# A change to a kernel

A Trainium2 kernel in raw Bass. Each change is traced through the code before it is run; then its result is given, and at the end why.

## The inputs

From the reference program:

~~~python
kernel_name = 'mk_early_fusion_d1_tok_img512_r4_66f2b7'
~~~

The reference program's inputs, by name, type and shape:

~~~text
x: float32 [32, 128, 50, 3]
txt: float32 [32, 128, 128]
L0_tok_W0: float32 [3, 64]
L0_tok_as0: float32 [4, 16]
L0_tok_ad0: float32 [4, 16]
L0_tok_bg0: float32 [64]
L0_tok_R0: float32 [3, 64]
L0_tok_g0: float32 [64]
L0_tok_b0: float32 [64]
L0_tok_W1: float32 [64, 128]
L0_tok_as1: float32 [4, 32]
L0_tok_ad1: float32 [4, 32]
L0_tok_bg1: float32 [128]
L0_tok_R1: float32 [64, 128]
L0_tok_g1: float32 [128]
L0_tok_b1: float32 [128]
L0_tok_W2: float32 [128, 64]
L0_tok_as2: float32 [4, 16]
L0_tok_ad2: float32 [4, 16]
L0_tok_bg2: float32 [64]
L0_tok_R2: float32 [128, 64]
L0_tok_g2: float32 [64]
L0_tok_b2: float32 [64]
L0_tok_fpW: float32 [3200, 128]
L0_tok_fpb: float32 [128]
L0_tok_fng: float32 [128]
L0_tok_fnb: float32 [128]
L0_tok_edge_index: int32 [2, 148]
L0_attn_w_k1: float32 [128, 128]
L0_attn_w_k2: float32 [128, 128]
L0_attn_w_v1: float32 [128, 128]
L0_attn_w_v2: float32 [128, 128]
L0_attn_w_q1: float32 [128, 128]
L0_attn_w_q2: float32 [128, 128]
L0_attn_conv_k_w: float32 [128, 1, 4]
L0_attn_conv_k_b: float32 [128]
L0_attn_conv_v_w: float32 [128, 1, 4]
L0_attn_conv_v_b: float32 [128]
L0_attn_conv_q_w: float32 [128, 1, 4]
L0_attn_conv_q_b: float32 [128]
L0_attn_gate_d_w: float32 [128, 128]
L0_attn_gate_d_b: float32 [128]
L0_attn_gate_lr_w: float32 [128, 128]
L0_attn_gate_lr_b: float32 [128]
L0_attn_gate_m_w: float32 [128, 128]
L0_attn_gate_m_b: float32 [128]
L0_attn_w_out: float32 [128, 128]
L0_attn_mem_w1: float32 [256, 128]
L0_attn_mem_w2: float32 [128, 256]
L0_attn_mom1: float32 [256, 128]
L0_attn_mom2: float32 [128, 256]
L0_ffn_router_w: float32 [8, 128]
L0_ffn_w1: float32 [8, 512, 128]
L0_ffn_b1: float32 [8, 512]
L0_ffn_w2: float32 [8, 128, 512]
L0_ffn_b2: float32 [8, 128]
~~~

## The kernel

This version passes the check below. Parts that the changes do not touch are left out, as marked.

~~~python
import numpy as np
import concourse.bass as bass
from concourse import mybir
from contextlib import ExitStack
G, J, DIN = 4096, 50, 3
HEADS = 4
F0, F1, F2 = 64, 128, 64
P = 128
GH = 2
STEPS = G // (P * GH)
J_EDGES = 2 * (J - 1) + J
CJ = 4
NCH = (J + CJ - 1) // CJ
NCOL = CJ * P
# ... lines 15 to 34 stand in the diff
def joints(c):
# ... lines 36 to 41 stand in the diff
    ctx = ExitStack()
    with ctx:
        def sb(name, shape, dt=fp32):
            return ctx.enter_context(nc.sbuf_tensor(name, shape, dt))
        def sem(name):
            return ctx.enter_context(nc.semaphore(name))
# ... lines 48 to 51 left out
        X2 = sb("X2", [P, GH, J * P])
        X2f = X2[:].rearrange("p a n -> p (a n)")
        setup_at = [0]
        def setup_const(name, dtype=fp32):
            p, n = A[name].shape
            consts[name] = X2f[0:p, setup_at[0]:setup_at[0] + n].bitcast(dtype)
            setup_at[0] += n
            return consts[name]
        W0T, abd0 = setup_const("W0T"), setup_const("abd0")
        raw0 = setup_const("raw0")
        W1T, R1T, abd1, W1 = setup_const("W1T"), setup_const("R1T"), setup_const("abd1"), const("W1")
        W2T, R2T, abd2, W2 = setup_const("W2T"), setup_const("R2T"), setup_const("abd2"), const("W2")
# ... lines 64 to 70 stand in the diff
        wq1, wq2, mw1, mw2, wout = (const(n) for n in ("wq1", "wq2", "mw1", "mw2", "wout"))
        rw, w1, w2, b2 = const("rw"), const("w1"), const("w2"), const("b2")
# ... lines 73 to 77 left out
            return vec[:, VEC[name]:VEC[name] + 1]
# ... lines 79 to 94 stand in the diff
        N4 = GH * JP * HEADS
        NS = GH * (JP + 2) * 8
        R = sb("R", [P, 2 * NS + 6 * N4])
        DX = R[:, 0:2 * NCOL].rearrange("p (a n) -> p a n", a=2)
        DR = R[:, 2 * NCOL:6 * NCOL].rearrange("p (g a n) -> p g a n", g=GH, a=2)
        TA = R[:, 6 * NCOL:8 * NCOL].rearrange("p (a n) -> p a n", a=2)
        S = R[:, 0:NS].rearrange("p (a j r) -> p a j r", a=GH, r=8)
# ... lines 102 to 105 left out
        Pt = sb("Pt", [P, 4 * CJ, 2, 3, JS * HEADS], bf16)
# ... lines 107 to 113 stand in the diff
        S2 = X1[:, 4 * NCOL:4 * NCOL + NS].rearrange("p (a j r) -> p a j r", a=GH, r=8)
        S0 = X1[:, 4 * NCOL + NS:t0].rearrange("p (a j r) -> p a j r", a=GH, r=8)
# ... lines 116 to 122 left out
        TB = sb("TB", [P, NCOL])
        def edge_scores(l):
# ... lines 125 to 133 stand in the diff
        HOT_D = SQ[0:EH, 0, 2 * J:2 * J + 2 * JP].rearrange("e (t j) -> e t j", t=2)
        CN = R[:, 2 * NCOL:2 * NCOL + J * JP // 2].bitcast(bf16).rearrange("p (j i) -> p j i", j=J)
# ... lines 136 to 141 left out
        HG = SQ[:, 0, 0:2 * P].rearrange("p (g n) -> p g n", g=GH)
# ... lines 143 to 149 stand in the diff
        RG = DX[:, 1, 0:CJ * RR // 2].bitcast(bf16).rearrange("p (q k n) -> p q k n", q=CJ, k=3)
        RP = sb("RP", [RR, NCOL], bf16)
# ... lines 152 to 169 left out
        tix = sb("tix", [P, 4, 8], u32)
# ... lines 171 to 180 stand in the diff
        seeded = sem("seeded")
# ... lines 182 to 184 left out
        sr_sb = sem("sr_sb")
        s_ps = sem("s_ps")
# ... lines 187 to 193 left out
        y_pad = sem("y_pad")
# ... lines 195 to 200 left out
        t_ok = sem("t_ok")
        z_ps = sem("z_ps")
        zs_ok = sem("zs_ok")
        sq_ok = sem("sq_ok")
        v_ps = sem("v_ps")
        vw_sb = sem("vw_sb")
# ... lines 207 to 210 left out
        r_ps = sem("r_ps")
        u_ok = sem("u_ok")
        x_ok = sem("x_ok")
# ... lines 214 to 248 left out
        en_ok = sem("en_ok")
        hot_ok = sem("hot_ok")
        cn_ps = sem("cn_ps")
        flag_ok = sem("flag_ok")
# ... lines 253 to 263 left out
        def _(sp):
# ... lines 265 to 270 left out
            def step(s, chain):
                sp.wait_ge(y_ok, s + 2)
                for gh in range(GH):
                    sp.dma_start(X0[:, gh, :, :], A["x"][s + 1, gh]).then_inc(x0_in, 16)
# ... lines 275 to 277 left out
            sp.wait_ge(flag_ok, 1)
# ... lines 279 to 286 left out
        def _(pool):
# ... lines 288 to 291 left out
            nc.gpsimd.memset(A2[:], 0.0)
            nc.gpsimd.memset(X1[:, J * P:], 0.0)
# ... lines 294 to 307 stand in the diff
                        pool.wait_ge(d_ps, s * AGG + 1)
                    o = c * NCOL
                    nc.gpsimd.tensor_tensor(DX[:, c % 2, 0:n], X1[:, o + P:o + P + n], X1[:, o:o + n],
# ... lines 311 to 317 stand in the diff
                with pool.Fori(0, STEPS) as s:
# ... lines 319 to 323 left out
        def _(pe):
# ... lines 325 to 332 left out
            mm(bank[1][:, 0:F1], W1T[:], C1[:], start=True, stop=False)
# ... lines 334 to 340 stand in the diff
            pe.wait_ge(hot_ok, 1)
# ... lines 342 to 346 left out
            pe.wait_ge(setup_sb, 2)
            def keep_warm(k, b=bV):
                for _ in range(k):
                    mm(b[:], sel1[:, 0, :], sel1[:, 0:4, :].rearrange("p j f -> p (j f)"), start=True, stop=True)
# ... lines 351 to 398 left out
            def step(s, chain):
                pe.wait_ge(y_ok, s + 2)
                pe.wait_ge(hid_sb, s * E * MT + 1)
# ... lines 402 to 408 stand in the diff
                    if l == 0:
                        pe.wait_ge(yt_sb, s * 4 + 4)
# ... lines 411 to 421 stand in the diff
                        keep_warm(32)
                        pe.wait_ge(parts_ok, s * 2 + l)
                        for k in range(4):
                            atp = bA[k // 2][k % 2][:].bitcast(bf16)
                            for t in range(2):
                                for q in range(CJ):
                                    src = Pt[:, k * CJ + q, t, :, :].rearrange("p k n -> p (k n)")
# ... lines 429 to 433 left out
                    def product_d(n):
# ... lines 435 to 437 left out
                        if k > 0:
                            pe.wait_ge(d_sb, s * AGG + k)
# ... lines 440 to 447 left out
                    def spread_alpha(n):
                        c, gh = task(l, n)
                        k, cols = a0 + n, joints(c) * P
                        if k >= 2:
                            pe.wait_ge(t_ok, s * AGG + k)
                        o = (c // JS) * NCOL
                        for sign in range(2):
# ... lines 455 to 457 left out
                            else:
                                for g in range(GH):
                                    last = mm(b[64 * g:64 * g + 64, 0:cols], sel2[:, c % JS, :],
# ... lines 461 to 478 stand in the diff
                            for g in range(GH):
                                mm(z[64 * g:64 * g + 64, 0:cols], WR2[:], X2[:, g, o:o + cols], start=True, stop=False,
                                   skip_group_check=True)
# ... lines 482 to 527 stand in the diff
                        own(n)
# ... lines 529 to 534 left out
                    for n in range(NT[l] + 2):
# ... lines 536 to 541 left out
                        if 1 <= n <= NT[l]:
                            if n - 1 >= early:
# ... lines 544 to 555 stand in the diff
                    for q in range(CJ):
                        last = nc.tensor.transpose(bank[0][:].bitcast(bf16)[0:RR, q * P:q * P + P],
                                                   RG[:, q, :, :].rearrange("p k n -> p (k n)"), identb[:])
# ... lines 559 to 574 stand in the diff
                    last = nc.tensor.transpose(bank[1][:, t * P:t * P + P], Xn[:, t, :], ident[:])
# ... lines 576 to 647 left out
            pe.wait_ge(flag_ok, 1)
# ... lines 649 to 655 left out
        @block.scalar
# ... lines 657 to 667 stand in the diff
                    with act.Fori(0, J) as jp:
                        if l == 1 and again:
                            A_(XJ[:, 0, :], X1[:, bass.ds(jp * P, P)], ACT.Copy).then_inc(g_xj, 1)
                        if l == 2 and again:
                            A_(XJ, X2[:, :, bass.ds(jp * P, P)], ACT.Copy).then_inc(g_xj, 1)
                        act.wait_ge(ge_in, ((s * 3 + l) * 2 + again) * J + jp + 1)
                        A_(GW, GW, ACT.Exp).then_inc(ge_out, 1)
                        if l and again:
# ... lines 676 to 678 left out
                            if l == 1:
                                A_(HG[:, 0, :], bank[6][:, 0:P], ACT.Copy)
                                A_(HG[:, 1, :], bank[7][:, 0:P], ACT.Copy).then_inc(g_at, 1)
                            else:
                                A_(HG[:, 0, :], bank[6][:, 0:P], ACT.Copy).then_inc(g_at, 1)
            def numerators(s, l, F):
                act.wait_ge(f_ok, s * 3 + l + 1)
                A_(F[:].rearrange("p k n -> p (k n)"), F[:].rearrange("p k n -> p (k n)"), ACT.Exp).then_inc(exp_ok, 1)
            def step(s, chain):
                for l in range(3):
                    base, a0 = T0[l], T0[l] - NCH
# ... lines 690 to 709 stand in the diff
                    if l and chain:
                        numerators(s, l, Fb)
                        for k in range(2):
                            act.wait_ge(at_ps, s * 8 + 4 * (l - 1) + k + 1)
                            A_(AT[:, 0, k, :], bA[0][k][0:AR, :].bitcast(bf16), ACT.Copy).then_inc(at_act, 1)
                    if l == 0:
                        for b in range(4):
                            act.wait_ge(yt_ps, s * 4 + b + 1)
                            n = min(4, NCH - 4 * b) * P
                            A_(YT[:, 4 * b * P:4 * b * P + n], bank[4 + b][:, 0:n], ACT.Copy).then_inc(yt_sb, 1)
                    def take_d(n):
                        c, gh = task(l, n)
                        k, cols = a0 + n, joints(c) * P
                        act.wait_ge(d_ps, s * AGG + k + 2)
                        if l == 1:
                            if n >= 2:
                                act.wait_ge(t_ok, s * AGG + k)
                            A_(DR[:, gh, c % 2, 0:cols], bD[:, 0:cols], ACT.Copy).then_inc(d_sb, 1)
                        else:
                            if n >= 3:
                                act.wait_ge(t_ok, s * AGG + k - 1)
                            A_(HS[c % 3][:, 0:cols], bD[:, 0:cols], ACT.Copy).then_inc(d_sb, 1)
                    def square(n):
# ... lines 733 to 751 stand in the diff
                        take_d(0)
                    for n in range(NT[l] + 1):
                        if l == 1 and n < NT[l] and chain:
# ... lines 755 to 769 stand in the diff
                A_(Q1, bank[2][:], ACT.Silu).then_inc(q1_sb, 1)
                act.wait_ge(q2_ps, s + 1)
                A_(QC[:, :, 3:], bank[3][:].rearrange("p (b t) -> p b t", b=GH), ACT.Copy).then_inc(q2_sb, 1)
                act.wait_ge(cv_ok, s + 1)
                A_(QD, QD, ACT.Silu, bias=v("cb")).then_inc(cs_self, 1)
                act.wait_ge(cs_self, s + 1)
                A_(QS, QD, ACT.Square).then_inc(cs_ok, 1)
                for m in range(2):
                    act.wait_ge(mh_ps, s * 2 + m + 1)
                    A_(MH[:, m, :], bank[6 - m][:], ACT.Silu).then_inc(mh_sb, 1)
                act.wait_ge(rt_ps, s + 1)
                A_(RT[:], bank[7][:], ACT.Copy).then_inc(rt_sb, 1)
# ... lines 782 to 784 left out
                A_(XT[:], bank[1][:], ACT.Copy).then_inc(xt_sb, 1)
# ... lines 786 to 788 left out
                for k in range(E * MT):
# ... lines 790 to 796 left out
                    A_(HD[:, e % 2, m, :], bank[4 + k % 4][:], ACT.Gelu,
                       bias=vec[:, FB1 + k:FB1 + k + 1]).then_inc(hid_sb, 1)
# ... lines 799 to 804 left out
            act.wait_ge(flag_ok, 1)
# ... lines 806 to 816 left out
        def _(dve):
            TT, TS, STT = nc.vector.tensor_tensor, nc.vector.tensor_scalar, nc.vector.scalar_tensor_tensor
# ... lines 819 to 823 left out
            nc.vector.tensor_copy(A0b[:].rearrange("p d r -> p (d r)"), bank[0][:, 0:24])
# ... lines 825 to 832 stand in the diff
            nc.vector.tensor_copy(EN, edges).then_inc(en_ok, 1)
# ... lines 834 to 849 left out
            nc.vector.tensor_copy(flag[:], other[:]).then_inc(flag_ok, 1)
            dve.wait_ge(setup_sb, 2)
            def step(s, chain, warm_up=False):
                per_step, first = (LINKS, LINKS_FIRST) if chain else (LINKS_ANY, LINKS_FIRST_ANY)
                links[0] = 0 if warm_up else first
                def link(ins):
                    links[0] += 1
# ... lines 857 to 869 stand in the diff
                        last = fn(lambda k: Pt[:, 0:rows16, t, k, 0:(m1 - m0) * 4],
# ... lines 871 to 965 left out
                def attend_any(s, l):
# ... lines 967 to 982 left out
                    def scores(jp):
                        for gh in range(GH):
                            TT(per_gh(GW, gh), every_joint(Sl[:, gh, jp + 1, 0:4]), order(Sl[:, gh, 1:JP + 1, 4:8]), ALU.add)
                        TS(GK, CN[:, jp, :], 0.0, NEG, ALU.is_equal, ALU.mult)
                        dve.drain()
                        STT(GW, GW, 0.2, GW, ALU.mult, ALU.max)
                        dve.drain()
                        for gh in range(GH):
                            TT(per_gh(GW, gh), per_gh(GW, gh), order(GK.unsqueeze(2).to_broadcast([P, JP, 4])), ALU.add)
                        dve.drain()
# ... lines 993 to 1035 left out
                    def group(jp1, g, fn):
                        gi = s * GROUPS + (0 if l == 1 else GROUPS1) + jp1 * ng + g
                        dve.wait_ge(g_mm, gi + 1)
                        for n in range(4 * g, min(4 * g + 4, nt)):
                            c, gh = task(l, n)
                            cols, o = joints(c) * P, c * NCOL
                            dst = X2[:, gh, o:o + cols] if l == 1 else X1[:, o:o + cols]
# ... lines 1043 to 1053 left out
                    with dve.Fori(0, J) as jp:
# ... lines 1055 to 1063 left out
                        sets(lambda part, al, re: TT(part(2), re, part(1), ALU.subtract), 8, GW, GR).then_inc(g_parts, 1)
# ... lines 1065 to 1080 left out
                if warm_up:
                    for part in range(7):
                        attend_0(s, part)
                    assert links[0] == first, links[0]
                    return
# ... lines 1086 to 1091 stand in the diff
                            attend_chain(l)
                        else:
                            attend_any(s, l)
                    def neighbours(n):
                        c, gh = task(l, n)
                        k, cols = a0 + n, joints(c) * P
# ... lines 1098 to 1104 stand in the diff
                            return
                        if l == 2:
                            dve.wait_ge(t_ok, s * AGG + k + 1)
                            dve.wait_ge(d_sb, s * AGG + a0 + min(n + 2, NCH))
# ... lines 1109 to 1114 left out
                        else:
# ... lines 1116 to 1122 stand in the diff
                        TT(ta[:, 0:cols], ap[:, 0:cols], DR[:, slot, c % 2, 0:cols], ALU.mult)
                        if c == 0:
                            nc.vector.memset(TB[:, 0:P], 0.0)
                        else:
# ... lines 1127 to 1144 stand in the diff
                    link(TT(vp, rp, RG[:, :, 0, :], ALU.subtract))
# ... lines 1146 to 1153 stand in the diff
                        last = nc.vector.bn_stats(st[:, t, :], src)
# ... lines 1155 to 1163 left out
                def row(k):
# ... lines 1165 to 1262 left out
def _layout(i):
# ... lines 1264 to 1284 left out
    rows0 = np.zeros((16, HEADS, F0 // HEADS), f)
    for h in range(HEADS):
# ... lines 1287 to 1297 stand in the diff
    chain = ((abs(apart) <= 1) & (np.arange(JP) < J)[None]).astype(f)
# ... lines 1299 to 1302 left out
        return np.eye(k, dtype=f) - f(1.0 / k)
    def twin(x):
# ... lines 1305 to 1322 stand in the diff
        for j in range(JS):
# ... lines 1324 to 1326 left out
    cols = [t["bg1"], twice(t["bg2"]), twice(t["g0"]), twice(t["b0"]), t["g1"], t["b1"], twice(t["g2"]), twice(t["b2"]),
            m["conv_q_b"]] + [m["conv_q_w"][:, 0, k] for k in range(4)]
# ... lines 1329 to 1353 left out
~~~

## The check

Each version is built for the chip and then run in the instruction-level simulator with its race detector on. The run must end, and the outputs must be finite and agree with the reference within bounds. A version can fail by a data race, a semaphore race, a deadlock, NaN or inf, wrong values, a read of memory that it has not written, or a refusal by the build. The simulator fills memory that was never written with NaN and refuses most reads of bytes that still belong to an earlier tile.

## Change 1, to the kernel above

~~~diff
--- before.py
+++ after.py
@@ -15,20 +15,26 @@
 JP = NCH * CJ
 JS = 10
 AR = 3 * JS * HEADS
-NT = [NCH, GH * NCH, NCH]
-T0 = [0, NCH, 3 * NCH]
-TASKS = 4 * NCH
-AGG = TASKS - NCH
+NG = (NCH + 3) // 4
+NT0 = 4 * (NG - 1) + J - CJ * CJ * (NG - 1)
+NT = [NT0, GH * NCH, NCH]
+T0 = [0, NT0, NT0 + GH * NCH]
+TASKS = NT0 + 3 * NCH
+AGG = 3 * NCH
+PAIRS = [(n + 1) // 2 for n in NT]
+P0 = [0, PAIRS[0], PAIRS[0] + PAIRS[1]]
+NPAIR = sum(PAIRS)
+BATCHES = [(n + 3) // 4 for n in NT]
+B0 = [0, BATCHES[0], BATCHES[0] + BATCHES[1]]
+NBATCH = sum(BATCHES)
+SQN = 6
 TOK = GH * 2 * P
 E, FF = 8, 512
 MT = FF // P
 HID = 256
 GROUPS1, GROUPS2 = (J + 1) * 7, (J + 1) * 4
 GROUPS = GROUPS1 + GROUPS2
-VR = GH * NCH
-SR = 8 * NCH
-C1S = (NCH + 1) // 2
-SR1 = C1S * GH * 8
+VR = 32
 RR = 3 * VR
 NEG = -3.0e38
 EPS = 1e-5
@@ -36,6 +42,8 @@
     return min(CJ, J - CJ * c)
 def task(l, n):
     return (n // GH, n % GH) if l == 1 else (n, None)
+def task0(n):
+    return n // 4, n % 4, CJ if n < 4 * (NG - 1) else 1
 def build(nc, A, out):
     fp32, bf16, i32, u32 = mybir.dt.float32, mybir.dt.bfloat16, mybir.dt.int32, mybir.dt.uint32
     ALU, ACT = mybir.AluOpType, mybir.ActivationFunctionType
@@ -64,7 +72,7 @@
         C1, C2, ones, ident = (const(n) for n in ("C1", "C2", "ones", "ident"))
         V1, V2 = const("V1"), const("V2")
         sel1f, sel2f = setup_const("sel1"), setup_const("sel2")
-        selr1f, selr2f = setup_const("selr1"), setup_const("selr2")
+        ohf = setup_const("oh")
         vec = const("vec")
         rows = const("rows")
         fpW = const("fpW")
@@ -79,16 +87,15 @@
         edges, iota = setup_const("edges", i32), setup_const("iota")
         chain_counts = setup_const("chain")
         A0b = sb("A0b", [P, DIN, 8])
-        A1 = sb("A1", [P, 2 * SR1 - 16])
-        A2 = sb("A2", [P, 2 * SR - 8])
+        A1 = sb("A1", [P, 16 + 16 + 16])
+        A2 = sb("A2", [P, 24 + 8 + 24])
         WR1 = sb("WR1", [P, F1])
         WR2 = sb("WR2", [P, F2])
-        W0bd = sb("W0bd", [P, CJ, P])
+        W0bd = sb("W0bd", [P, P])
         bgc = sb("bgc", [P, 2])
         sel1 = sb("sel1b", [AR, JS, P], bf16)
         sel2 = sb("sel2b", [AR, JS, F2], bf16)
-        selr1 = sb("selr1b", [RR, GH * NCH, P], bf16)
-        selr2 = sb("selr2b", [RR, NCH, P], bf16)
+        oh = sb("ohb", [RR, VR], bf16)
         identb = sb("identb", [P, P], bf16)
         X0 = sb("X0", [P, GH, J, DIN])
         dX0 = sb("dX0", [P, GH, J + 1, DIN])
@@ -107,7 +114,7 @@
         AT = sb("AT", [AR, 2, GH, 2 * CJ * P], bf16)
         NY = GH * NCH * CJ * 16
         y0 = 2 * MT * TOK + 3 * N4
-        Y = X2f[:, y0:y0 + NY].rearrange("p (c a j r) -> p c a j r", c=NCH, a=GH, r=16)
+        Y = X2f[:, y0:y0 + NY].rearrange("p (x a r) -> p x a r", a=GH, r=16)
         YT = X2f[:, y0 + NY:y0 + NY + NCH * P]
         X1 = sb("X1", [P, (J + 1) * P])
         t0 = 4 * NCOL + 2 * NS
@@ -125,9 +132,9 @@
             at = X2f[:, 2 * MT * TOK:2 * MT * TOK + 3 * N4] if l < 2 else X1[:, 0:3 * N4]
             return at.rearrange("p (k a n) -> p k a n", k=3, a=GH)
         def score_rows(l):
-            at = X2f[0:SR1, 0:2 * NCOL] if l < 2 else X1[0:SR, 4 * NCOL:6 * NCOL]
+            at = X2f[:, 0:2 * NCOL] if l < 2 else X1[:, 4 * NCOL:6 * NCOL]
             return at.rearrange("p (g n) -> p g n", g=2)
-        SQ = sb("SQ", [P, 2, NCOL])
+        SQ = sb("SQ", [P, SQN, NCOL])
         EH = J_EDGES // 2
         EN = SQ[0:EH, 1, 0:4]
         HOT_S = SQ[0:EH, 0, 0:2 * J].rearrange("e (t j) -> e t j", t=2)
@@ -143,7 +150,7 @@
         GY = X1[:, 0:GH * J * 12].rearrange("p (g j r) -> p g j r", g=GH, r=12)
         GT4 = X1[:, GH * J * 12:GH * J * 12 + J * 12].rearrange("p (j h d) -> p j h d", h=HEADS, d=DIN)
         NVR = CJ * VR
-        VW = TA[0:VR, 1, :]
+        VW = TA[:, 1, :]
         VB = TA[:, 0, 0:NVR]
         RV = TB[:, 0:NVR]
         RN = DX[:, 0, 0:NVR]
@@ -171,10 +178,42 @@
         gw = sb("gw", [P, 4, 2])
         gate, tif = LG, PB
         HD = X2f[:, 0:2 * MT * TOK].rearrange("p (a m t) -> p a m t", a=2, m=MT)
-        bank = [ctx.enter_context(nc.psum_tensor(f"bank{i}", [P, NCOL], fp32)) for i in range(8)]
+        banks = ctx.enter_context(nc.psum_tensor("bank", [P, 8, NCOL], fp32))
+        bank = [banks[:, i, :] for i in range(8)]
         bD, bV = bank[0], bank[5]
         bA = [[bank[1], bank[2]], [bank[6], bank[7]]]
         bZ = [bank[3], bank[4]]
+        bZ0 = [bank[3], bank[4], bank[6], bank[7]]
+        bR = [banks[:, 1:3, :], banks[:, 6:8, :]]
+        def score_view(l, b, gh, h):
+            if l == 1:
+                t = bank[6 + b].rearrange("p (c j i g r) -> p i c j g r", c=CJ, j=CJ, i=2, g=GH)
+            else:
+                t = bank[6 + b].rearrange("p (j c g i r) -> p c i j g r", j=CJ, c=2, g=GH, i=4)
+            return t[:, h, :, :, gh, :]
+        def joint_view(l, b, gh, h):
+            x = S[:, gh, 1 + 32 * b:33 + 32 * b if b == 0 else 49, :]
+            if l == 1:
+                return x[:, 16 * h:16 * h + 16, :].rearrange("p (c j) r -> p c j r", j=CJ)
+            return x.rearrange("p (i c j) r -> p c i j r", c=2, j=CJ)[:, h, :, :, :]
+        X1c = X1[:, 0:(NG - 1) * CJ * NCOL].rearrange("p (c x) -> p c x", x=NCOL)
+        def out0(n):
+            g, j, nc_ = task0(n)
+            if nc_ == 1:
+                return X1[:, (CJ * (NCH - 1) + j) * P:(CJ * (NCH - 1) + j + 1) * P].unsqueeze(1)
+            return X1c[:, CJ * g:CJ * g + CJ, j * P:j * P + P]
+        def pair_out(l, m):
+            if l == 0:
+                g, j, nc_ = task0(2 * m)
+                if nc_ == 1:
+                    o = (CJ * (NCH - 1) + j) * P
+                    return X1[:, o:o + 2 * P]
+                return X1c[:, CJ * g:CJ * g + CJ, j * P:j * P + 2 * P]
+            if l == 1:
+                o = m * NCOL
+                return X2[:, :, o:o + joints(m) * P]
+            o, e = 2 * m * NCOL, min(2 * (m + 1) * NCOL, J * P)
+            return X1[:, o:e]
         c_loaded = sem("c_loaded")
         setup_ps = sem("setup_ps")
         setup_sb = sem("setup_sb")
@@ -294,14 +333,13 @@
             nc.gpsimd.memset(QC[:], 0.0).then_inc(seeded, 1)
             pool.wait_ge(seeded, 1)
             pool.wait_ge(setup_sb, 2)
-            nc.gpsimd.memset(Y[:].rearrange("p c a j r -> p (c a j r)"), 1.0).then_inc(y_pad, 1)
+            nc.gpsimd.memset(Y[:].rearrange("p x a r -> p (x a r)"), 1.0).then_inc(y_pad, 1)
             def step(s, chain):
                 if chain:
                     pool.wait_ge(parts_ok, s * 2 + 1)
                 for c in range(NCH) if chain else ():
                     n = joints(c) * P
-                    last = min(NCH - 1, (CJ * c + joints(c)) // CJ)
-                    pool.wait_ge(x_ok, s * TASKS + last + 1)
+                    pool.wait_ge(x_ok, s * NPAIR + PAIRS[0])
                     if c >= 2:
                         pool.wait_ge(d_ps, s * AGG + GH * (c - 1) + 1)
                     else:
@@ -311,7 +349,7 @@
                                             ALU.subtract).then_inc(dx_ok, 1)
                 pool.wait_ge(fp_ps, s + 1)
                 nc.gpsimd.tensor_tensor(carrier[:, 0:1], mhalf[:], mhalf[:], ALU.add)
-                nc.gpsimd.memset(Y[:].rearrange("p c a j r -> p (c a j r)"), 1.0).then_inc(y_pad, 1)
+                nc.gpsimd.memset(Y[:].rearrange("p x a r -> p (x a r)"), 1.0).then_inc(y_pad, 1)
             pool.wait_ge(flag_ok, 1)
             graph = pool.value_load(flag[0:1, 0:1])
             with pool.If(graph == 0):
@@ -334,7 +372,7 @@
             mm(bank[1][:, 0:F1], R1T[:], C1[:], start=False, stop=True)
             mm(bank[2][:, 0:F2], W2T[:], C2[0:F2, 0:F2], start=True, stop=False)
             mm(bank[2][:, 0:F2], R2T[:], C2[0:F2, 0:F2], start=False, stop=True)
-            for q in range(CJ * GH):
+            for q in range(GH):
                 last = mm(bank[3][:, F0 * q:F0 * q + F0], raw0[:, P * q:P * q + P], C2[0:F0, 0:F0], start=True, stop=True)
             last.then_inc(setup_ps, 1)
             pe.wait_ge(setup_sb, 2)
@@ -402,7 +440,7 @@
                 for b in range(4):
                     for c in range(4 * b, min(4 * b + 4, NCH)):
                         last = nc.tensor.transpose(bank[4 + b][:, (c - 4 * b) * P:(c - 4 * b + 1) * P],
-                                                   Y[:, c, :, :, :].rearrange("p a j r -> p (a j r)"), ident)
+                                                   Y[:, CJ * c:CJ * c + CJ, :, :].rearrange("p x a r -> p (x a r)"), ident)
                     last.then_inc(yt_ps, 1)
                 for l in range(3):
                     base, a0 = T0[l], T0[l] - NCH
@@ -411,11 +449,9 @@
                     else:
                         pe.wait_ge(sr_sb, s * 2 + l)
                         SC = score_rows(l)
-                        nr = SR1 if l == 1 else SR
                         for b in range(2):
                             for q in range(CJ):
-                                last = nc.tensor.transpose(bank[6 + b][:, q * nr:q * nr + nr], SC[:, b, q * P:q * P + P],
-                                                           ident[0:nr, 0:nr])
+                                last = nc.tensor.transpose(bank[6 + b][:, q * P:q * P + P], SC[:, b, q * P:q * P + P], ident)
                         last.then_inc(s_ps, 1)
                     def alpha_parts():
                         pe.wait_ge(exp_ok, s * 3 + l + 1)
@@ -461,18 +497,22 @@
                                               AT[:, sign, g, o:o + cols], start=True, stop=True)
                         last.then_inc(a_ps, 1)
                     def own(n):
+                        k = base + n
+                        if l == 0:
+                            g, j, nc_ = task0(n)
+                            if n >= 4:
+                                pe.wait_ge(sq_ok, s * TASKS + k - 3)
+                            mm(bZ0[n % 4][:, 0:nc_ * P], W0bd[32 * j:32 * j + 32, :],
+                               YT[32 * j:32 * j + 32, CJ * g * P:(CJ * g + nc_) * P],
+                               start=True, stop=True).then_inc(z_ps, 1)
+                            return
                         c, gh = task(l, n)
-                        k, cols = base + n, joints(c) * P
+                        cols = joints(c) * P
                         o = c * NCOL
                         z = bZ[k % 2]
-                        if k >= 2:
-                            pe.wait_ge(zs_ok, s * TASKS + k - 1)
-                            pe.wait_ge(sq_ok, s * TASKS + k - 1)
-                        if l == 0:
-                            for j in range(joints(c)):
-                                last = mm(z[:, j * P:j * P + P], W0bd[:, j, :], YT[:, c * P:c * P + P], start=True, stop=True)
-                            last.then_inc(z_ps, 1)
-                        elif l == 1:
+                        pe.wait_ge(zs_ok, s * TASKS + k - 1)
+                        pe.wait_ge(sq_ok, s * TASKS + k - 1)
+                        if l == 1:
                             mm(z[:, 0:cols], WR1[64 * gh:64 * gh + 64, :], X1[64 * gh:64 * gh + 64, o:o + cols],
                                start=True, stop=False)
                         else:
@@ -482,46 +522,61 @@
                     def plus_neighbours(n):
                         c, gh = task(l, n)
                         k, cols = base + n, joints(c) * P
-                        pe.wait_ge(t_ok, s * AGG + k - NCH + 2)
-                        mm(bZ[k % 2][:, 0:cols], (C1 if l == 1 else C2)[:], TA[:, (k - NCH) % 2, 0:cols],
+                        pe.wait_ge(t_ok, s * AGG + k - NT0 + 2)
+                        mm(bZ[k % 2][:, 0:cols], (C1 if l == 1 else C2)[:], TA[:, (k - NT0) % 2, 0:cols],
                            start=False, stop=True, skip_group_check=(l == 2)).then_inc(z_ps, 1)
-                    def variance(n):
-                        c, gh = task(l, n)
-                        k, cols = base + n, joints(c) * P
-                        pe.wait_ge(sq_ok, s * TASKS + k + 1)
-                        row = c if gh is None else gh * NCH + c
-                        mm(bV[0:VR, 0:cols], (V1 if l == 1 else V2)[:, VR - 1 - row:2 * VR - 1 - row], SQ[:, k % 2, 0:cols],
-                           start=(n == 0), stop=(n == NT[l] - 1), skip_group_check=True).then_inc(v_ps, 1)
-                    def spread_rstd(n):
-                        c, gh = task(l, n)
-                        k, cols = base + n, joints(c) * P
-                        if n >= 4:
-                            pe.wait_ge(u_ok, s * TASKS + k - 3)
-                        sel = selr2[:, c, :] if gh is None else selr1[:, gh * NCH + c, :]
-                        mm(bA[n % 2][n // 2 % 2][:, 0:cols], sel, RP[:, 0:cols], start=True, stop=True)\
-                            .then_inc(r_ps, 1)
-                    def scores(n):
-                        c, gh = task(l, n)
-                        cols, o = joints(c) * P, c * NCOL
-                        pe.wait_ge(x_ok, s * TASKS + base + n + 1)
-                        if l == 0:
-                            w = SR1 - 16 * (c % C1S + 1)
-                            last = mm(bank[3 + c // C1S][0:SR1, 0:cols], A1[:, w:w + SR1], X1[:, o:o + cols],
-                                      start=(c % C1S == 0), stop=(c in (C1S - 1, NCH - 1)), skip_group_check=True)
-                        else:
-                            w = SR - 8 * (c + 1)
-                            last = mm(bank[3 + gh][0:SR, 0:cols], A2[:, w:w + SR], X2[:, gh, o:o + cols],
-                                      start=(c == 0), stop=(c == NCH - 1), skip_group_check=True)
-                        if n == NT[l] - 1:
+                    def width(n):
+                        return task0(n)[2] * P if l == 0 else joints(task(l, n)[0]) * P
+                    def variance(i):
+                        tasks = range(4 * i, min(4 * i + 4, NT[l]))
+                        pe.wait_ge(sq_ok, s * TASKS + base + tasks[-1] + 1)
+                        for n in tasks:
+                            q, cols = n % 4, width(n)
+                            v = V1[:, VR - 1 - i:2 * VR - 1 - i] if l == 1 else V2[:, VR - 2 - 2 * i:2 * VR - 2 - 2 * i]
+                            last = mm(bV[32 * q:32 * q + 32, 0:cols], v, SQ[:, n % SQN, 0:cols],
+                                      start=(i == 0), stop=(n + 4 >= NT[l]), skip_group_check=True)
+                        last.then_inc(v_ps, 1)
+                    def spread_rstd(m):
+                        if m >= 2:
+                            pe.wait_ge(u_ok, s * NPAIR + P0[l] + m - 1)
+                        for n in range(2 * m, min(2 * m + 2, NT[l])):
+                            q, i, cols = n % 4, n // 4, width(n)
+                            b = bR[m % 2][:, n % 2, 0:cols]
+                            if l == 1:
+                                r = VR // 4 * q + i
+                                last = mm(b, oh[:, r:r + 1].to_broadcast([RR, P]), RP[:, 0:cols], start=True, stop=True)
+                            else:
+                                r = VR // 4 * q + 2 * i
+                                for g in range(GH):
+                                    last = mm(b[64 * g:64 * g + 64, :], oh[:, r + g:r + g + 1].to_broadcast([RR, 64]),
+                                              RP[:, 0:cols], start=True, stop=True)
+                        last.then_inc(r_ps, 1)
+                    def scores(i):
+                        pe.wait_ge(x_ok, s * NPAIR + P0[l] + min(2 * i + 2, PAIRS[l]))
+                        slots = 2 if l == 0 else 4
+                        k = i % slots
+                        for n in range(4 * i, min(4 * i + 4, NT[l])):
+                            q, cols = n % 4, width(n)
+                            b = bank[3 + i // slots][32 * q:32 * q + 32, 0:cols]
+                            if l == 0:
+                                b = b.rearrange("p (c t) -> p c t", t=P)
+                                last = mm(b, A1[:, 16 - 16 * k:48 - 16 * k], out0(n), start=(k == 0), stop=(k == slots - 1),
+                                          skip_group_check=True)
+                            else:
+                                c, gh = task(l, n)
+                                o = c * NCOL
+                                last = mm(b, A2[:, 24 - 8 * k:56 - 8 * k], X2[:, gh, o:o + cols], start=(k == 0),
+                                          stop=(k == slots - 1), skip_group_check=True)
+                        if 4 * i + 4 >= NT[l]:
                             last.then_inc(sr_ps, 1)
-                    def projection(n):
-                        pe.wait_ge(x_ok, s * TASKS + base + n + 1)
-                        for j in range(CJ * n, CJ * n + joints(n)):
+                    def projection(m):
+                        pe.wait_ge(x_ok, s * NPAIR + P0[l] + m + 1)
+                        for j in range(2 * CJ * m, min(2 * CJ * (m + 1), J)):
                             for gh in range(GH):
                                 r = slice(64 * gh, 64 * gh + 64)
                                 last = mm(bank[3 + gh][:, 0:P], X1[r, j * P:j * P + P], fpW[r, j * P:j * P + P],
                                           start=(j == 0), stop=(j == J - 1))
-                        if n == NCH - 1:
+                        if m == PAIRS[l] - 1:
                             last.then_inc(fp_ps, 1)
                     early = 2 if l and chain else 0
                     for n in range(early):
@@ -544,12 +599,12 @@
                                 own(n - 1)
                             if l:
                                 plus_neighbours(n - 1)
-                        if n >= 2:
-                            variance(n - 2)
+                        if n >= 2 and ((n - 2) % 4 == 3 or n - 2 == NT[l] - 1):
+                            variance((n - 2) // 4)
                     pe.wait_ge(vw_sb, s * 3 + l + 1)
                     keep_warm(1)
                     for q in range(CJ):
-                        last = nc.tensor.transpose(bank[0][:, q * VR:q * VR + VR], VW[:, q * P:q * P + P], ident[0:VR, 0:VR])
+                        last = nc.tensor.transpose(bank[0][:, q * P:q * P + P], VW[:, q * P:q * P + P], ident)
                     last.then_inc(vt_ps, 1)
                     keep_warm(18)
                     pe.wait_ge(rg_ok, s * 3 + l + 1)
@@ -559,16 +614,15 @@
                     last.then_inc(rg_ps, 1)
                     keep_warm(4)
                     pe.wait_ge(rp_ok, s * 3 + l + 1)
-                    for n in range(NT[l] + 3):
-                        if n < NT[l]:
-                            spread_rstd(n)
-                        if n >= 3:
-                            if n == 3:
-                                keep_warm(5)
-                            if l < 2:
-                                scores(n - 3)
-                            else:
-                                projection(n - 3)
+                    for m in range(PAIRS[l] + 2):
+                        if m < PAIRS[l]:
+                            spread_rstd(m)
+                        if m == 2:
+                            keep_warm(5)
+                        if m >= 2 and l == 2:
+                            projection(m - 2)
+                        if m >= 2 and l < 2 and (m % 2 == 1 or m == PAIRS[l] + 1):
+                            scores((m - 2) // 2)
                 keep_warm(26)
                 pe.wait_ge(h_ok, s + 1)
                 for t in range(4):
@@ -657,11 +711,10 @@
         def _(act):
             A_ = nc.scalar.activation
             act.wait_ge(setup_ps, 1)
-            A_(W0bd[:].rearrange("p j f -> p (j f)"), bank[3][:], ACT.Copy)
+            A_(W0bd[:], bank[3][:, 0:P], ACT.Copy)
             A_(sel1[:].rearrange("p j f -> p (j f)"), sel1f[:], ACT.Copy)
             A_(sel2[:].rearrange("p j f -> p (j f)"), sel2f[:], ACT.Copy)
-            A_(selr1[:].rearrange("p j f -> p (j f)"), selr1f[:], ACT.Copy)
-            A_(selr2[:].rearrange("p j f -> p (j f)"), selr2f[:], ACT.Copy)
+            A_(oh[:], ohf[:], ACT.Copy)
             A_(identb[:], ident[:], ACT.Copy).then_inc(setup_sb, 1)
             def softmax_any(s, l):
                 for again in range(2):
@@ -690,20 +743,12 @@
                     if l:
                         act.wait_ge(sr_ps, s * 2 + l)
                         SC = score_rows(l)
-                        nr = SR1 if l == 1 else SR
-                        A_(SC[:, 0, :], bank[3][0:nr, :], ACT.Copy)
-                        A_(SC[:, 1, :], bank[4][0:nr, :], ACT.Copy).then_inc(sr_sb, 1)
+                        A_(SC[:, 0, :], bank[3][:], ACT.Copy)
+                        A_(SC[:, 1, :], bank[4][:], ACT.Copy).then_inc(sr_sb, 1)
                         act.wait_ge(s_ps, s * 2 + l)
                         for gh in range(GH):
-                            if l == 2:
-                                last = A_(S[:, gh, 1:JP + 1, :].rearrange("p (c q) r -> p q c r", q=CJ),
-                                          bank[6 + gh][:, 0:CJ * SR].rearrange("p (q c r) -> p q c r", q=CJ, r=8), ACT.Copy)
-                            else:
-                                for b, chunks in ((0, C1S), (1, NCH - C1S)):
-                                    j0 = 1 + CJ * C1S * b
-                                    t = bank[6 + b][:, 0:CJ * SR1].rearrange("p (q c g r) -> p q c g r", q=CJ, c=C1S, g=GH)
-                                    last = A_(S[:, gh, j0:j0 + CJ * chunks, :].rearrange("p (c q) r -> p q c r", q=CJ),
-                                              t[:, :, 0:chunks, gh, :], ACT.Copy)
+                            for h in range(2):
+                                last = A_(joint_view(l, 0, gh, h), score_view(l, 0, gh, h), ACT.Copy)
                         last.then_inc(s_sb, 1)
                     if l and not chain:
                         softmax_any(s, l)
@@ -733,19 +778,22 @@
                         c, gh = task(l, n)
                         k, cols = base + n, joints(c) * P
                         act.wait_ge(z_ps, s * TASKS + k + 1)
-                        if k >= 2:
-                            act.wait_ge(v_ps, s * TASKS + k - 1)
-                        bias = bgc[:, l - 1:l] if l else 0.0
+                        if n >= SQN:
+                            act.wait_ge(v_ps, s * NBATCH + B0[l] + (n - SQN) // 4 + 1)
+                        bias = bgc[:, l - 1:l]
                         o = c * NCOL
                         dst = X2[:, gh, o:o + cols] if l == 1 else X1[:, o:o + cols]
                         A_(dst, bZ[k % 2][:, 0:cols], ACT.Identity, bias=bias).then_inc(zs_ok, 1)
-                        A_(SQ[:, k % 2, 0:cols], bZ[k % 2][:, 0:cols], ACT.Square, bias=bias).then_inc(sq_ok, 1)
-                    def gelu(n):
-                        c, gh = task(l, n)
-                        k, cols = base + n, joints(c) * P
-                        o = c * NCOL
-                        act.wait_ge(u_ok, s * TASKS + k + 1)
-                        dst = X2[:, gh, o:o + cols] if l == 1 else X1[:, o:o + cols]
+                        A_(SQ[:, n % SQN, 0:cols], bZ[k % 2][:, 0:cols], ACT.Square, bias=bias).then_inc(sq_ok, 1)
+                    def square_0(n):
+                        cols = task0(n)[2] * P
+                        act.wait_ge(zs_ok, s * TASKS + n + 1)
+                        if n >= SQN:
+                            act.wait_ge(v_ps, s * NBATCH + (n - SQN) // 4 + 1)
+                        A_(SQ[:, n % SQN, 0:cols], bZ0[n % 4][:, 0:cols], ACT.Square).then_inc(sq_ok, 1)
+                    def gelu(m):
+                        act.wait_ge(u_ok, s * NPAIR + P0[l] + m + 1)
+                        dst = pair_out(l, m)
                         A_(dst, dst, ACT.Gelu, bias=v(f"b{l}"), scale=v(f"g{l}"))\
                             .then_inc(x_ok, 1)
                     if l == 2 and chain:
@@ -755,15 +803,17 @@
                             take_d(n)
                         if l == 2 and n + 1 < NT[l] and chain:
                             take_d(n + 1)
-                        if 1 <= n <= NT[l]:
+                        if 1 <= n <= NT[l] and l:
                             square(n - 1)
-                    act.wait_ge(v_ps, s * TASKS + base + NT[l])
-                    A_(VW, bV[0:VR, :], ACT.Copy).then_inc(vw_sb, 1)
+                        if 1 <= n <= NT[l] and l == 0:
+                            square_0(n - 1)
+                    act.wait_ge(v_ps, s * NBATCH + B0[l] + BATCHES[l])
+                    A_(VW, bV[:], ACT.Copy).then_inc(vw_sb, 1)
                     A_(carrier[:, 2:3], mhalf[:], ACT.Gelu)
                     act.wait_ge(rg_ps, s * 3 + l + 1)
                     A_(RP[:], bank[0][0:RR, 0:NCOL // 2].bitcast(bf16), ACT.Copy).then_inc(rp_ok, 1)
-                    for n in range(NT[l]):
-                        gelu(n)
+                    for m in range(PAIRS[l]):
+                        gelu(m)
                 act.wait_ge(xt_ps, s * 2 + 1)
                 A_(XT[:], bank[1][:], ACT.Copy).then_inc(xt_sb, 1)
                 act.wait_ge(q1_ps, s + 1)
@@ -825,8 +875,8 @@
             dve.wait_ge(seeded, 1)
             for gh in range(GH):
                 r = slice(64 * gh, 64 * gh + 64)
-                nc.vector.tensor_copy(A1[r, SR1 - 16 + 8 * gh:SR1 - 8 + 8 * gh], bank[0][r, 32:40])
-            nc.vector.tensor_copy(A2[:, SR - 8:SR], bank[0][:, 40:48])
+                nc.vector.tensor_copy(A1[r, 16 + 8 * gh:24 + 8 * gh], bank[0][r, 32:40])
+            nc.vector.tensor_copy(A2[:, 24:32], bank[0][:, 40:48])
             nc.vector.tensor_copy(bgc[:], bank[0][:, 48:50])
             nc.vector.tensor_copy(WR1[:], bank[1][:, 0:F1])
             nc.vector.tensor_copy(WR2[:], bank[2][:, 0:F2]).then_inc(setup_sb, 1)
@@ -857,13 +907,8 @@
                     ins.then_inc(dve_link, 1)
                     dve.wait_ge(dve_link, s * per_step + links[0])
                 def write_y(gh, heads12):
-                    for c0, c1 in ((0, NCH - 1), (NCH - 1, NCH)):
-                        a, b = CJ * c0, min(CJ * c1, J)
-                        w4 = (b - a) // (c1 - c0)
-                        for r0, src in ((0, heads12[:, a:b, :]), (12, X0[:, gh, a:b, :])):
-                            n = src.shape[2]
-                            last = nc.vector.tensor_copy(Y[:, c0:c1, gh, 0:w4, r0:r0 + n],
-                                                         src.rearrange("p (c j) r -> p c j r", j=w4))
+                    nc.vector.tensor_copy(Y[:, 0:J, gh, 0:12], heads12)
+                    last = nc.vector.tensor_copy(Y[:, 0:J, gh, 12:15], X0[:, gh, :, :])
                     return last
                 def sets(fn, rows16, *tensors):
                     for t, (m0, m1) in enumerate(((0, JS), (JS, NCH))):
@@ -1086,6 +1131,13 @@
                 for l in range(3):
                     base, a0 = T0[l], T0[l] - NCH
                     if l:
+                        dve.wait_ge(s_ps, s * 2 + l)
+                        for gh in range(GH):
+                            for h in range(1 if l == 1 else 2):
+                                t = score_view(l, 1, gh, h)
+                                nc.vector.tensor_copy(joint_view(l, 1, gh, h), t[:, 0:4 if l == 1 else 2, :, :])
+                            t = score_view(l, 1, gh, 1 if l == 1 else 0)
+                            nc.vector.tensor_copy(S[:, gh, 49:J + 1, :], t[:, 0 if l == 1 else 2, 0:J - 48, :])
                         dve.wait_ge(s_sb, s * 2 + l)
                         pad_scores(S)
                         if chain:
@@ -1098,7 +1150,7 @@
                         slot = gh or 0
                         if not chain:
                             if k >= 2:
-                                dve.wait_ge(z_ps, s * TASKS + NCH + k - 1)
+                                dve.wait_ge(z_ps, s * TASKS + NT0 + k - 1)
                             o = c * NCOL
                             dst = X2[:, gh, o:o + cols] if l == 1 else X1[:, o:o + cols]
                             nc.vector.tensor_copy(TA[:, k % 2, 0:cols], dst).then_inc(t_ok, 1)
@@ -1116,7 +1168,7 @@
                             dve.wait_ge(d_sb, s * AGG + k + 1)
                         dve.wait_ge(a_ps, s * AGG + k + 1)
                         if k >= 2:
-                            dve.wait_ge(z_ps, s * TASKS + NCH + k - 1)
+                            dve.wait_ge(z_ps, s * TASKS + NT0 + k - 1)
                         dve.wait_ge(t_ok, s * AGG + k + 1)
                         ap, am = bA[k % 2]
                         ta = TA[:, k % 2, :]
@@ -1127,18 +1179,35 @@
                             TT(TB[:, 0:P], am[:, 0:P], DR[:, slot, (c - 1) % 2, NCOL - P:NCOL], ALU.mult)
                         link(TT(TB[:, P:cols], am[:, P:cols], DR[:, slot, c % 2, 0:cols - P], ALU.mult))
                         TT(ta[:, 0:cols], ta[:, 0:cols], TB[:, 0:cols], ALU.subtract).then_inc(t_ok, 1)
-                    def normalise(n):
-                        c, gh = task(l, n)
-                        k, cols = base + n, joints(c) * P
-                        o = c * NCOL
-                        dve.wait_ge(r_ps, s * TASKS + k + 1)
-                        dst = X2[:, gh, o:o + cols] if l == 1 else X1[:, o:o + cols]
-                        TT(dst, dst, bA[n % 2][n // 2 % 2][:, 0:cols], ALU.mult).then_inc(u_ok, 1)
+                    def take_z0(n):
+                        cols = task0(n)[2] * P
+                        dve.wait_ge(z_ps, s * TASKS + n + 1)
+                        nc.vector.tensor_copy(out0(n), bZ0[n % 4][:, 0:cols].rearrange("p (c t) -> p c t", t=P))\
+                            .then_inc(zs_ok, 1)
+                    def normalise(m):
+                        dve.wait_ge(r_ps, s * NPAIR + P0[l] + m + 1)
+                        dst, b = pair_out(l, m), bR[m % 2]
+                        if l == 0 and task0(2 * m)[2] > 1:
+                            dst = dst.rearrange("p c (j t) -> p c j t", t=P)
+                            b = b.rearrange("p j (c t) -> p c j t", t=P)
+                        elif l == 0:
+                            dst, b = dst.rearrange("p (j t) -> p j t", t=P), b[:, :, 0:P]
+                        elif l == 1:
+                            b = b[:, :, 0:joints(m) * P]
+                        elif 2 * m + 1 < NCH:
+                            dst = dst.rearrange("p (j t) -> p j t", t=NCOL)
+                        else:
+                            b = b[:, 0, 0:joints(2 * m) * P]
+                        TT(dst, dst, b, ALU.mult).then_inc(u_ok, 1)
                     if l:
                         for n in range(NT[l]):
                             neighbours(n)
+                    else:
+                        for n in range(NT[l]):
+                            take_z0(n)
                     dve.wait_ge(vt_ps, s * 3 + l + 1)
-                    link(TS(VB, bank[0][:, 0:NVR], EPS, None, ALU.add))
+                    link(TS(VB.rearrange("p (q a n) -> p q a n", q=CJ, a=4),
+                            bank[0].rearrange("p (q a n) -> p q a n", q=CJ, a=4)[:, :, :, 0:VR // 4], EPS, None, ALU.add))
                     rsqrt(RV, VB, RN)
                     vp, rp = (x.rearrange("p (q n) -> p q n", q=CJ) for x in (VB, RV))
                     link(nc.vector.tensor_copy(RG[:, :, 0, :], rp))
@@ -1146,8 +1215,8 @@
                     link(nc.vector.tensor_copy(RG[:, :, 1, :], vp))
                     TT(RG[:, :, 2, :], vp, RG[:, :, 1, :], ALU.subtract).then_inc(rg_ok, 1)
                     dve.wait_ge(zs_ok, s * TASKS + base + NT[l])
-                    for n in range(NT[l]):
-                        normalise(n)
+                    for m in range(PAIRS[l]):
+                        normalise(m)
                 def stats(srcs):
                     n = len(srcs)
                     for t, src in enumerate(srcs):
@@ -1287,11 +1356,11 @@
         rows0[3 * h:3 * h + 3, h] = t["W0"].reshape(DIN, HEADS, -1)[:, h]
     rows0[12:15] = t["R0"].reshape(DIN, HEADS, -1)
     rows0[15] = t["bg0"].reshape(HEADS, -1)
-    raw = np.zeros((F0, CJ, GH, GH, CJ, 16), f)
+    raw = np.zeros((F0, GH, CJ, GH, 16), f)
     for j in range(CJ):
         for g in range(GH):
-            raw[:, j, g, g, j, :] = rows0.reshape(16, F0).T
-    o["raw0"] = raw.reshape(F0, CJ * GH * P)
+            raw[:, g, j, g, :] = rows0.reshape(16, F0).T
+    o["raw0"] = raw.reshape(F0, GH * P)
     o["edges"] = t["edge_index"].reshape(2, 2, J_EDGES // 2).transpose(2, 0, 1).reshape(J_EDGES // 2, 4)
     o["iota"] = np.broadcast_to(np.arange(JP, dtype=f)[None], (P, JP))
     apart = np.arange(J)[:, None] - np.arange(JP)[None]
@@ -1305,18 +1374,12 @@
         z = np.zeros_like(x)
         return np.block([[x, z], [z, x]])
     o["C1"], o["C2"] = centre(F1), twin(centre(F2))
-    v1, v2 = np.zeros((P, 2 * VR - 1), f), np.zeros((P, 2 * VR - 1), f)
+    v1, v2 = np.zeros((P, 2 * VR - 1), f), np.zeros((P, 2 * VR - 2), f)
     v1[:, VR - 1] = 1.0 / F1
-    v2[:F2, VR - 1] = 1.0 / F2
-    v2[F2:, VR - 1 + NCH] = 1.0 / F2
+    v2[:F2, VR - 2] = 1.0 / F2
+    v2[F2:, VR - 1] = 1.0 / F2
     o["V1"], o["V2"] = v1, v2
-    r1, r2 = np.zeros((RR, GH * NCH, P), f), np.zeros((RR, NCH, P), f)
-    for part in range(3):
-        for c in range(NCH):
-            for g in range(GH):
-                r1[VR * part + g * NCH + c, g * NCH + c] = 1.0
-                r2[VR * part + g * NCH + c, c, F2 * g:F2 * g + F2] = 1.0
-    o["selr1"], o["selr2"] = r1.reshape(RR, -1), r2.reshape(RR, -1)
+    o["oh"] = np.concatenate([np.eye(VR, dtype=f)] * 3)
     o["ones"], o["ident"] = np.ones((P, P), f), np.eye(P, dtype=f)
     for name, width in (("sel1", F1), ("sel2", F2)):
         s = np.zeros((3, JS, HEADS, JS, HEADS, width // HEADS), f)
~~~

### Trace

1. Diff in order.
- Constants: NT, T0, TASKS, AGG, PAIRS, BATCHES, SQN, VR=32.
- `task0`.
- `oh` replaces `selr1`/`selr2`.
- A1, A2 and W0bd shrink; Y is relaid as (x a r); `score_rows` takes all partitions; SQ gets 6 slots; VW takes all rows.
- One PSUM tensor `banks`; bZ0, bR and the view helpers.
- Pool: Y memset views, `x_ok` wait.
- PE: setup products, YT transposes, score transposes, `own`, `plus_neighbours`, batched `variance`, paired `spread_rstd`, `scores`, `projection`, loops.
- ACT: setup copies, half of the score unpack, `square`, `square_0`, paired `gelu`.
- DVE: A1/A2 fill, `write_y`, the other half of the score unpack, `take_z0`, `z_ps` waits with NT0, paired `normalise`, VB gather.
- Host tables: raw0, V1, V2, oh.

2. Constants by hand. NCH=13, NG=4, NT0 = 12+50-48 = 14. NT=[14,26,13], T0=[0,14,40], TASKS=53, AGG=39, PAIRS=[7,13,7], P0=[0,7,20], NPAIR=27, BATCHES=[4,7,4], B0=[0,4,11], NBATCH=15. Before the change T0 was [0,13,39].

3. Space. SQ grows by 4*2048 = 8192 bytes. W0bd gives back 1536, selr1 6656, selr2 3328, A1 640, A2 576; `oh` and V1/V2 add about 156. The net is smaller.

4. Layer 0 `own`. Does the K=32 slice meet the right data? YT row = 32j+16a+r, and W0bd row = 32j+16g+r from `raw[:, g, j, g, :]`. For n=0, g=0, j=0 reads chunks 0..3; n=11 reads chunks 8..11 with j=3; n=12,13 read chunk 12 with joints 48,49. The row starts 0/32/64/96 are the ones the Trainium skill on TensorE names as row tiles, and four consecutive tasks use four different banks 3,4,6,7. `yt_sb >= s*4+4` frees banks 4, 6 and 7. From n=4, `sq_ok >= k-3` means task n-4 was squared, and `square_0` had waited on `zs_ok`, so the DVE read is covered too. ACT and DVE therefore never share the bank at once. Closed.

5. SQ ring. n=6 waits v_ps batch 0, n=7 batch 0, n=10 batch 1, n=13 batch 1. Variance i waits sq_ok through task 4i+3, and task 4i+3 needs at most batch i-1. No cycle. The previous layer is covered by `act.wait_ge(v_ps, ... BATCHES[l])`.

6. Variance rows. The V1 window 31-i:63-i puts 1/F1 in column i; the V2 window 30-2i:62-2i puts its pair in columns 2i, 2i+1. i reaches 6 for layer 1 and 3 for the others, so each index is below 8. The first matmul in every quadrant is 512 wide with start=True, so all of bV is written. The gather takes 8 rows of each 32, giving row 8q+index, and `spread_rstd` selects `VR // 4 * q + i` or `+ 2 * i + g`. Match.

7. Layer 0 pairs. `spread_rstd` m=0 uses banks 1,2 and m=1 uses 6,7; m=2 waits u_ok >= 1. Pair 6 has widths 128 and 128, and its destination is X1 columns 6144..6400. `scores` puts batches 0,1 in bank 3 and 2,3 in bank 4; the last waits x_ok >= 7. Layer 0 reaches its end.

8. Score unpack at layer 1. ACT reads bank 6 only (b=0) and DVE bank 7 only (b=1); the S rows are 1..32 and 33..50, disjoint. No collision.

9. The aggregation counters. The hunks keep `base, a0 = T0[l], T0[l] - NCH` as context on PE and on DVE, and the same line stands unchanged on ACT. What is a0 now? Layer 1: 14-13 = 1. Layer 2: 40-13 = 27. Earlier they were 0 and 26. The number of aggregation tasks is still AGG = 39, numbered 0..38. `plus_neighbours` and the DVE `z_ps` wait were moved to NT0, which assumes aggregation index 0 at layer 1's first task; a0 does not give it.

10. Follow layer 1, step s=0, chain path. PE `product_d(0)` has k = a0+0. The printed guard is `if k > 0: pe.wait_ge(d_sb, s * AGG + k)`. The header's index line is left out, but the printed `spread_alpha`, `take_d` and `neighbours` have `k, cols = a0 + n`. With k=1 it asks d_sb >= 1. The visible increments of d_sb are in ACT `take_d`, and take_d(0) first waits `d_ps >= s * AGG + k + 2` = 3. In the old numbering that was 2 after the first product, so d_ps has a standing offset of one; 3 now needs the second product. PE waits for ACT's first copy, and ACT waits for products PE has not issued.

11. Does an independent place confirm this? DVE `neighbours(n)` is fully printed in its index: `k, cols = a0 + n, ...`. It waits `t_ok >= s*AGG + k + 1` and then raises t_ok once at the end. Old n=0: waits 1, so one increment precedes the layer; the old `plus_neighbours(0)` wait of 2 agrees. New n=0: k=1, waits 2. Only the end of neighbours(0) itself would bring t_ok to 2. Even past its `d_sb` and `a_ps` waits, DVE would stop on its own later increment.

12. Could a surplus increment supply it? Per-step waits advance by AGG = 39, which equals 26+13 neighbour tasks, so no spare increment fits. Even passed, `z_ps >= NT0 + k - 1` at n=1 and the TA slot `k % 2` on DVE against `(k - NT0) % 2` on PE would disagree. The non-chain path has that slot mismatch as well: DVE fills TA slot (n+1)%2 and PE reads n%2.

13. Remaining places. x_ok at Pool is PAIRS[0]=7, all of layer 0. `projection` m=6 takes joints 48,49. `pair_out` at layer 2, m=6, is 256 wide. V and oh host shapes agree with the slices. zs_ok is raised by DVE in layer 0 and ACT afterwards, with z_ps chains between them.

14. Weighing. The layer 0 rework traces clean. The unchanged `T0[l] - NCH`, with T0[1] now 14, shifts every aggregation wait counted from `a0` by one. The first meeting is at the start of layer 1 in step 0, on every schedule: PE, ACT and DVE each wait for a count that only work behind the wait can supply. The forecast is a hang, ahead of the wrong TA slot.

Verdict before the run: it deadlocks (chance of passing: 4 in 100).

### Result

The version failed with a data race.

~~~text
RaceCondition: Single-core race (core 0)
READ(X2) without proper synchronization with prior op WRITE(X2) which is Pool instruction #12, but this READ is only synchronized with Pool instructions through #11.
Prior Instruction I-186 :  PL Memset wait:S[setup_sb]>=2 out=[dt.float32@X2_set+5344:[[12800, 128], [1, 1664]]] mode=Const constant=1065353216  update:S[y_pad]++1
Current Instruction I-5673 : DVE TensorTensor wait:S[en_ok]>=2 out=[dt.float32@X2_set+2803:[[12800, 128], [1, 2600]]] in=[dt.float32@X2_set+2803:[[12800, 128], [1, 2600]], dt.bfloat16@R_set+2048:[[8448, 128], [1, 2600]]] op=AluOpType.not_equal  update:S[en_ok]++1
~~~

## Trying a fix

The DVE TensorTensor reads and writes X2 columns 2803 to 5402, 50 * 52 values, evidently `chain_counts`. Pool's memset of Y starts at y0 = 4096 + 1248 = 5344 and knows only `setup_sb`. DVE is synchronized with Pool only through #11, so 59 columns race. Shrinking `raw0` by 768 columns and replacing `selr1`, `selr2` (4992) with `oh` (32) moved the table down from 8531, which was clear of Y. The memset must follow the comparison. A wait for `flag_ok` gives that, and Pool needs the flag next anyway. Step 9's slip is also real: T0[1] = 14 makes a0 = 1. The three printed `T0[l] - NCH` become `T0[l] - NT0`.

~~~diff
--- before.py
+++ after.py
@@ -334,4 +334,5 @@
             pool.wait_ge(seeded, 1)
             pool.wait_ge(setup_sb, 2)
+            pool.wait_ge(flag_ok, 1)
             nc.gpsimd.memset(Y[:].rearrange("p x a r -> p (x a r)"), 1.0).then_inc(y_pad, 1)
             def step(s, chain):
@@ -444,5 +445,5 @@
                     last.then_inc(yt_ps, 1)
                 for l in range(3):
-                    base, a0 = T0[l], T0[l] - NCH
+                    base, a0 = T0[l], T0[l] - NT0
                     if l == 0:
                         pe.wait_ge(yt_sb, s * 4 + 4)
@@ -740,5 +741,5 @@
             def step(s, chain):
                 for l in range(3):
-                    base, a0 = T0[l], T0[l] - NCH
+                    base, a0 = T0[l], T0[l] - NT0
                     if l:
                         act.wait_ge(sr_ps, s * 2 + l)
@@ -1130,5 +1131,5 @@
                     return
                 for l in range(3):
-                    base, a0 = T0[l], T0[l] - NCH
+                    base, a0 = T0[l], T0[l] - NT0
                     if l:
                         dve.wait_ge(s_ps, s * 2 + l)
~~~

The memset then follows the DVE copy that raises `flag_ok`, which comes after the comparison. Pool contributes nothing printed between the old memset and its own flag wait, so a new cycle is unlikely, unless a left-out line before the flag waits for `y_pad`. With a0 = 0 and 26 the aggregation counts again run over 0 to 38 and the TA slots agree. What remains is a later fault in the large rework that the early stop hid. Chance of passing: 72 in 100.

The patched version passed the check.

The run confirms the two mends together; the version was not run on a chip. The patch cures the race and keeps the whole change. It gives up filling Y while the graph flag is still being computed. The kept `pool.wait_ge(setup_sb, 2)` may now be redundant. That X2 column 2803 starts `chain_counts`, and that the comparison precedes `flag_ok`, rest partly on left-out lines. The three `a0` edits were not tested alone.

## Why change 1 failed

Two accesses on different engines to the same bytes, at least one of them a write, need a chain of waits that puts the later one after the earlier one. The message applies this rule, and the Trainium skill's architecture page agrees: the engines run in parallel, and unsynchronised access to one memory is a real hazard. Before the change the placement protected these lines: the table lay above Y's end at 7008, so the wait for the setup copies was enough.

On a chip. A chip could be harmed: an early fill can falsify the graph flag (not run).

The second fault has its own rule. An engine cannot pass a wait for a count that only its own later work brings about, so the aggregation index has to start at 0 at layer 1's first task.

The trace in hindsight. No step visited the overlay of setup tables on X2. Step 3 counted SBUF bytes saved by dropping `selr1` and `selr2`, but not that `setup_at[0] += n` moves `edges`, `iota` and `chain_counts`. Step 1 listed the Pool fill as a mere change of views. It was assumed, unchecked, that the shorter tables only free space. Placing `chain_counts = setup_const("chain")` against `Y = X2f[:, y0:y0 + NY]` would have raised the question. DVE's `flag_ok` copy stands after its `setup_sb` increment, a sign that the Pool wait need not cover the tables read in between.

The stale `a0` of steps 9 to 12 is a second fault by the printed counts. DVE `neighbours(0)` would wait for `t_ok` 2 with 1 available, so a hang is likely; it was not run alone. The patched version has `T0[l] - NT0` in all three places. The error in step 14 was calling it the first fault met, when setup comes earlier.

To carry over. When a change resizes or drops a table in a packed overlay, recompute the start of every later table and compare it with each buffer sharing those bytes. Then check that the wait before that buffer's first write covers the last reader of the moved table.
